# A change to a kernel

A Trainium2 kernel in raw Bass. Each change is traced through the code before it is run; then its result is given, and at the end why.

## The inputs

From the reference program:

~~~python
kernel_name = 'mk_gnn_resnorm_d4_gnn_r64_7b1b7d'
~~~

The reference program's inputs, by name, type and shape:

~~~text
x: float32 [50000, 128]
src: int32 [12500]
dst: int32 [12500]
edge_attr_128: float32 [12500, 128]
edge_weight: float32 [12500]
L0_gnn_W_conv: float32 [128, 128]
L0_gnn_b_conv: float32 [128]
L0_gnn_W_aggr: float32 [256, 128]
L0_gnn_b_aggr: float32 [128]
L1_gnn_weight: float32 [128, 128]
L1_gnn_bias: float32 [128]
L2_gnn_u: float32 [1, 128]
L2_gnn_W1: float32 [256, 128]
L2_gnn_b1: float32 [128]
L2_gnn_g1: float32 [128]
L2_gnn_be1: float32 [128]
L2_gnn_W2: float32 [256, 128]
L2_gnn_b2: float32 [128]
L2_gnn_g2: float32 [128]
L2_gnn_be2: float32 [128]
L3_gnn_W: float32 [128, 128]
L3_gnn_b: float32 [128]
~~~

## The kernel

This version passes the check below. Parts that the changes do not touch are left out, as marked.

~~~python
import numpy as np
import concourse.bass as bass
from concourse import mybir
from contextlib import ExitStack
P = 128
D = 128
G = 7
NODES, EDGES = 50000, 12500
NT = 392
NG = NT // G
NPAD = P * NT
ET = 98
EG = ET // G
EPAD = ET * P
LASTROWS = EDGES - (ET - 1) * P
CW = 132
ZERO_ROW = EPAD - 1
NOWHERE = 100000.0
LN_EPS, BN_EPS = 1e-5, 1e-4
SEED = float(0x5F3759DF)
NEWTON = 3
ROUND = float(3 << 22)
class Step:
    def __init__(self, sem, lead=0, base=0):
        self.sem, self.lead, self.base = sem, lead, base
    def done(self, q):
        return q + (1 + self.lead + self.base)
    def prev(self, q):
        return q + (self.lead + self.base)
    def prev2(self, q):
        return q + (self.lead + self.base - 1)
class Mark:
    def __init__(self, sem, at):
        self.sem, self.at = sem, at
    def passed(self, eng):
        eng.wait_ge(self.sem, self.at)
class Chain:
    def __init__(self, sem, per, base=0):
        self.sem, self.per, self.base = sem, per, base
    def at(self, q, j):
        return q * self.per + (self.base * self.per + j)
    def done(self, q):
        return self.at(q, self.per)
    def prev(self, q):
        return self.at(q, 0)
def build(nc, x, xT, edge_attr, dst1, src, weight, W_conv_T, b_conv, W_aggr, b_aggr, W_l1, b_l1,
          W1, b1, g1, be1, W2, b2, g2, be2, W3_T, b3, out):
    f32, i32, f16, bf16 = mybir.dt.float32, mybir.dt.int32, mybir.dt.float16, mybir.dt.bfloat16
    ALU = mybir.AluOpType
    ACT = mybir.ActivationFunctionType
    AX = mybir.AxisListType
    ctx = ExitStack()
    with ctx:
        def sb(name, shape, dt=f32):
            return ctx.enter_context(nc.sbuf_tensor(name, shape, dt))
        def sem(name):
            return ctx.enter_context(nc.semaphore(name))
        def step(name, lead=0):
            return Step(sem(name), lead)
        def dram(name, shape, dt=f32):
            return nc.dram_tensor(name, shape, dt, kind="Internal").ap()
        def scratch(i):
            return WK[:, i, :].rearrange("p (k f) -> p k f", k=G)
# ... lines 64 to 67 left out
        xd_dram = dram("xd_dram", (EG, P, G * D))
        zd_dram = dram("zd_dram", (EG, P, G * D))
        YS = sb("YS", [P, ET, D])
        Z = sb("Z", [P, ET, D])
        EQ = sb("EQ", [P, ET, P], bf16)
        WK = sb("WK", [P, 12, G * D])
        XM = sb("XM", [P, G, CW])
        PT = sb("PT", [P, 2, G, CW])
        GS = sb("GS", [P, 2, G, CW])
        ident = sb("ident", [P, P])
# ... lines 78 to 91 left out
        KD = sb("KD", [P, ET]); WE = sb("WE", [P, ET])
        NS = sb("NS", [P, ET]); ND = sb("ND", [P, ET]); RC = sb("RC", [P, ET]); RCD = sb("RCD", [P, ET])
        REP = sb("REP", [P, ET]); REAL = sb("REAL", [P, ET])
        SRCI = sb("SRCI", [P, ET], i32); DSTI = sb("DSTI", [P, ET], i32)
        POSI = sb("POSI", [P, ET], i32); OUTI = sb("OUTI", [P, ET], i32)
        IX = sb("IX", [P, 2, G], i32)
        MASK = sb("MASK", [P, NT])
        Cmat = sb("Cmat", [P, ET])
        REPI = sb("REPI", [P, 1], i32)
        FR = sb("FR", [P, CW]); LR = sb("LR", [P, CW])
        ZH = sb("ZH", [P, 512], f16)
# ... lines 103 to 105 left out
        RV, RS, RT, NB = (sb(name, [P, 4 * G]) for name in ("RV", "RS", "RT", "NB"))
        ST = sb("ST", [P, 4, G, 6])
        MV = sb("MV", [P, 4, G, 2])
        MVS, MV2, MV3, MVD = (MV[:, n, :, :] for n in range(4))
        acc = ctx.enter_context(nc.psum_tensor("acc", [P, 2, 512], f32))
        pX = ctx.enter_context(nc.psum_tensor("pX", [P, 1024], f32))
        pY = ctx.enter_context(nc.psum_tensor("pY", [P, 1024], f32))
        pZ = ctx.enter_context(nc.psum_tensor("pZ", [P, 1024], f32))
        pW = acc[:, :, :].rearrange("p a c -> p (a c)")
        EQF, M, WAT, AT2 = 6, 7, 8, 9
        def tiles(t):
            return t[:, 0:G * D].rearrange("p (k f) -> p k f", k=G)
        pXt, pYt, pZt, pWt = tiles(pX), tiles(pY), tiles(pZ), tiles(pW)
# ... lines 119 to 121 left out
        PD, TD, PS_, TS_ = (WK[:, 4, n * ET:(n + 1) * ET] for n in range(4))
        KP, KS = WK[:, 3, 256:256 + ET], WK[:, 3, 384:384 + ET]
        RR = RCD[:, :]
        LK = WK[:, 6, 0:2 * ET].rearrange("p (t c) -> p t c", c=2)
# ... lines 126 to 129 left out
        GM, GP = WK[:, 7, 0:D + 1], WK[:, 7, 256:256 + D]
        iota_i = WK[:, 5, 0:NT].bitcast(i32)
        iota_h = WK[:, 5, NT:NT + NT // 2].bitcast(f16)
        OHP = WK[:, 10, :].bitcast(f16)[:, 0:4 * P].rearrange("p (a b c) -> p a b c", a=2, b=2)
        OHT = WK[:, 11, :].bitcast(f16)[:, 0:4 * NT].rearrange("p (a b c) -> p a b c", a=2, b=2)
# ... lines 135 to 142 left out
        def marks(name, n):
            s_ = sem(name)
            return [Mark(s_, m + 1) for m in range(n)]
# ... lines 146 to 161 left out
        def edge_steps(*names):
            out_ = {}
            for k in names:
                if k not in edge_sems:
                    edge_sems[k], counted[k] = sem("edges_" + k), 0
                out_[k] = Step(edge_sems[k], 1 if k in ("raw", "y", "s", "eaT", "T", "z") else 0, counted[k])
                counted[k] += EG
            return out_
        xs = edge_steps("ix", "T", "aT", "mm", "raw", "ys")
# ... lines 171 to 173 left out
        d1 = edge_steps("ix", "T", "aT", "mm", "c", "rc", "nd", "y", "sq", "sqrt", "r", "x1", "a", "s", "bn", "ag", "sqrt2", "r2", "x2")
# ... lines 175 to 179 left out
        gathered = [sem("gathered0"), sem("gathered1")]
        s2_ea = [sem("edge_features0"), sem("edge_features1")]
        bn_v, bn_t, bn_done, bn_b, bn_a = (bn_v1, bn_v2), (bn_t1, bn_t2), (bn_done1, bn_done2), (bn_b1, bn_b2), (bn_a1, bn_a2)
        d1_p, d1_st = sem("d1_sums"), sem("d1_stored")
# ... lines 184 to 188 left out
        CHAIN = 7 + 3 * NEWTON
# ... lines 190 to 195 left out
        def wait(eng, st, value):
            eng.wait_ge(st.sem if isinstance(st, (Step, Chain)) else st, value)
        def hold(eng):
            eng.sem_inc(carried, 1)
        def over(t):
            return t.unsqueeze(1).broadcast_to([P, G, D])
        def span(q):
            return bass.ds(q * G, G)
        def each_group(eng, body):
            with eng.Fori(0, EG // 2 - 1) as i:
                for u in (0, 1):
                    body(i * 2 + u, i, u, True)
            for u in (0, 1):
                body(EG - 2 + u, EG // 2 - 1, u, u == 0)
        @block.sync
        def _(sp):
# ... lines 212 to 224 left out
            def p1_load(q, u):
                wait(sp, p1["mm"], p1["mm"].prev2(q))
                sp.dma_start(WK[:, u, :], xT[bass.ds(q, 1), :, :].rearrange("a p c -> p (a c)")).then_inc(p1_x[u], 16)
            def p1_store(q, u):
                wait(sp, p1["x2"], p1["x2"].done(q))
                sp.dma_start(x2_dram[bass.ds(q, 1), :, :].rearrange("a p c -> p (a c)"), WK[:, 4 + u, :]).then_inc(p1_st[u], 16)
            def table_view(n, q, width):
                return table[n].rearrange("(t p) w -> p t w", p=P)[:, span(q), 0:width]
            def agg_store(n, q, i, u, width):
                a = n * EG + q
                wait(sp, ag["p"], ag["p"].done(a))
                sp.dma_start(table_view(n, q, width), PT[:, u, :, 0:width]).then_inc(ag_st[u], 16)
            def boundary(n, width):
                half = (n + 1) * EG // 2 * 16
                sp.wait_ge(ag_st[0], half)
                sp.wait_ge(ag_st[1], half)
                if n:
                    sp.wait_ge(bd_sc, 16 * n)
                t = table[n].rearrange("(t p) w -> t p w", p=P)
                sp.dma_start(FR[0:ET, 0:width], t[:, 0, :]).then_inc(bd_l, 16)
                sp.dma_start(LR[0:ET, 0:width], t[:, P - 1, :]).then_inc(bd_l, 16)
            def load_bias(n):
                sp.dma_start(parts_dram[n:n + 1, :, :], parts).then_inc(bias_st, 16)
                sp.wait_ge(bias_st, 16 * (n + 1))
                sp.dma_start(bias3[0:3, :], parts_dram[n, :, :]).then_inc(bias_l, 16)
# ... lines 250 to 252 left out
            for n in (0, 1, 2):
                sp.dma_start(x2_dram[NG + n, :, :].rearrange("p (k f) -> p k f", k=G), XM[:, :, 0:D]).then_inc(zgroup, 16)
            sp.wait_ge(zgroup, 48)
            tab_ready.passed(sp)
# ... lines 257 to 260 left out
            with sp.Fori(0, EG // 2) as i:
                for u in (0, 1):
                    q = i * 2 + u
                    wait(sp, eq_built, eq_built.prev2(q))
                    sp.dma_start(WK[:, 10 + u, :].bitcast(i32),
                                 dst1[bass.ds(q * (G * P) + 1, G * P)].rearrange("(a n) -> a n", a=1).broadcast_to([P, G * P]))\
# ... lines 267 to 279 left out
                    p1_load(q + (2 * EG + 2), u)
                    p1_store(q + 2 * EG, u)
                    agg_store(1, q, i, u, D)
            boundary(1, D)
            with sp.Fori(0, EG // 2) as i:
                for u in (0, 1):
                    q = i * 2 + u
                    wait(sp, s2["eaT"], s2["eaT"].prev2(q))
                    sp.dma_start(scratch(10 + u), edge_attr.rearrange("(t p) f -> p t f", p=P)[:, span(q), :]).then_inc(s2_ea[u], 16)
                    p1_load(q + (3 * EG + 2), u)
                    p1_store(q + 3 * EG, u)
            sp.wait_ge(bd_sc, 32)
            wait(sp, p1["gram"], p1["gram"].prev(NG))
            for u in (0, 1):
                sp.wait_ge(p1_x[u], 16 * (NG // 2 + 1))
            with sp.Fori(0, EG // 2) as i:
                for u in (0, 1):
                    q = i * 2 + u
                    wait(sp, d1["s"], d1["s"].prev(q))
                    sp.dma_start(XM[:, :, :], table_view(0, q, CW)).then_inc(d1_p, 16)
                    sp.dma_start(scratch(1), table_view(1, q, D)).then_inc(d1_p, 16)
                    agg_store(2, q, i, u, D)
                    wait(sp, d1["x2"], d1["x2"].done(q))
                    sp.dma_start(xd_dram[bass.ds(q, 1), :, :].rearrange("a p c -> p (a c)"), WK[:, 3, :]).then_inc(d1_st, 16)
            boundary(2, D)
            sp.wait_ge(d1_st, 16 * EG)
            sp.wait_ge(bd_sc, 48)
            with sp.Fori(0, EG // 2) as i:
                for u in (0, 1):
                    q = i * 2 + u
                    wait(sp, d2["T"], d2["T"].prev2(q))
                    sp.dma_start(WK[:, u, :], xd_dram[bass.ds(q, 1), :, :].rearrange("a p c -> p (a c)")).then_inc(d2_x[u], 16)
                    wait(sp, d2["z"], d2["z"].prev2(q))
                    sp.dma_start(scratch(3 + u), table_view(2, q, D)).then_inc(d2_p[u], 16)
                    wait(sp, d2["z"], d2["z"].done(q))
                    sp.dma_start(zd_dram[bass.ds(q, 1), :, :].rearrange("a p c -> p (a c)"), WK[:, 5 if u == 0 else 10, :]).then_inc(d2_st[u], 16)
            def p2_load(q, u):
                wait(sp, p2["t"], p2["t"].prev2(q))
                sp.dma_start(WK[:, u, :], x2_dram[bass.ds(q, 1), :, :].rearrange("a p c -> p (a c)")).then_inc(p2_x[u], 16)
            def p2_store(q, u):
                wait(sp, p2["o"], p2["o"].done(q))
                sp.dma_start(out.rearrange("(p t) f -> p t f", p=P)[:, span(q), :], GS[:, u, :, 0:D]).then_inc(p2_st[u], 16)
            sp.wait_ge(p1_st[0], 16 * NG // 2)
            sp.wait_ge(p1_st[1], 16 * NG // 2)
# ... lines 324 to 340 left out
            with sp.Fori(0, EG // 2) as i:
                for u in (0, 1):
                    q = i * 2 + u
                    wait(sp, d3["u2"], d3["u2"].prev(q))
                    sp.dma_start(WK[:, 6, :], xd_dram[bass.ds(q, 1), :, :].rearrange("a p c -> p (a c)")).then_inc(d3_l, 16)
                    sp.dma_start(WK[:, 7, :], zd_dram[bass.ds(q, 1), :, :].rearrange("a p c -> p (a c)")).then_inc(d3_l, 16)
                    sp.dma_start(scratch(8), table_view(3, q, D)).then_inc(d3_l, 16)
                    for n in range(3):
                        r = q * 3 + (EG + n)
# ... lines 350 to 358 left out
        def _(pool):
            pool.memset(ident[:, :], 0.0).then_inc(glink, 1)
            pool.memset(tri, 1.0).then_inc(glink, 1)
            pool.iota(iota_i, [[1, NT]], base=0, channel_multiplier=0).then_inc(consts, 1)
# ... lines 363 to 366 left out
            pool.affine_select(out=tri, in_=tri, compare_op=ALU.is_gt, fill=0.0,
                               base=0, pattern=[[1, P]], channel_multiplier=-1).then_inc(consts, 1)
            def gather_group(q, u, ix, index, rows_of, width):
                hold(pool)
                pool.tensor_copy(IX[:, u, :], index[:, span(q)]).then_inc(ix.sem, 1)
                wait(pool, ix, ix.done(q))
                hold(pool)
                for k in range(G):
                    pool.indirect_dma_start(GS[:, u, k, 0:width], None, rows_of,
                                            bass.IndirectOffsetOnAxis(ap=IX[:, u, k:k + 1], axis=0)).then_inc(gathered[u], 16)
            idx_ready.passed(pool)
            with pool.Fori(0, EG // 2) as i:
                for u in (0, 1):
                    q = i * 2 + u
                    wait(pool, xs["raw"], xs["raw"].prev2(q))
                    gather_group(q, u, xs["ix"], SRCI, x, D)
            cmask0.passed(pool)
            pool.affine_select(out=Cmat[0:ET, :], in_=Cmat[0:ET, :], compare_op=ALU.is_gt, fill=0.0,
                               base=0, pattern=[[-1, ET]], channel_multiplier=1).then_inc(cmask.sem, 1)
            tab_ready.passed(pool)
            pool.affine_select(out=MASK[:, :], in_=MASK[:, :], compare_op=ALU.is_gt, fill=0.0,
                               base=NODES, pattern=[[-1, NT]], channel_multiplier=-NT).then_inc(mask1.sem, 1)
            pool.wait_ge(tab_stored, 16)
            with pool.Fori(0, EG // 2) as i:
                for u in (0, 1):
                    q = i * 2 + u
                    wait(pool, lk_use, lk_use.prev2(q))
                    gather_group(q, u, lk["ix"], SRCI, lookup_dram, 2)
            def scatter_boundary(n, width):
                pool.wait_ge(bd_r, n + 1)
                pool.indirect_dma_start(table[n], bass.IndirectOffsetOnAxis(ap=REPI[0:ET, 0:1], axis=0), LR[0:ET, 0:width], None,
                                        bounds_check=EPAD - 1, oob_is_err=False).then_inc(bd_sc, 16)
                pool.wait_ge(bd_sc, 16 * (n + 1))
            ns_ready.passed(pool)
            scatter_boundary(0, CW)
            with pool.Fori(0, EG // 2) as i:
                for u in (0, 1):
                    q = i * 2 + u
                    wait(pool, s1["y"], s1["y"].prev2(q))
                    gather_group(q, u, s1["ix"], POSI, table[0], CW)
            scatter_boundary(1, D)
            with pool.Fori(0, EG // 2) as i:
                for u in (0, 1):
                    q = i * 2 + u
                    wait(pool, s2["s"], s2["s"].prev2(q))
                    gather_group(q, u, s2["ix"], POSI, table[1], D)
            wait(pool, s2["s"], s2["s"].prev(EG))
            with pool.Fori(0, EG // 2) as i:
                for u in (0, 1):
                    q = i * 2 + u
                    wait(pool, d1["T"], d1["T"].prev2(q))
                    gather_group(q, u, d1["ix"], DSTI, x, D)
                    bn_done1.passed(pool)
                    wait(pool, h1["s1"], h1["s1"].prev(q))
                    pool.tensor_tensor(scratch(9), Z[:, span(q), :], over(bn1B[:, 0, :]), ALU.mult).then_inc(h1["v1"].sem, 1)
                    wait(pool, h1["v1"], h1["v1"].done(q))
                    pool.tensor_tensor(scratch(9), scratch(9), over(bn1B[:, 1, :]), ALU.add).then_inc(h1["v"].sem, 1)
            scatter_boundary(2, D)
            wait(pool, d1["T"], d1["T"].prev(EG))
            with pool.Fori(0, EG // 2) as i:
                for u in (0, 1):
                    q = i * 2 + u
                    wait(pool, s4["z"], s4["z"].prev2(q))
                    gather_group(q, u, s4["ix"], POSI, table[2], D)
            def p2_add(q, u):
                wait(pool, p2["exp"], p2["exp"].done(q))
                pool.tensor_tensor(scratch(3), scratch(3), scratch(u), ALU.add).then_inc(p2["t"].sem, 1)
# ... lines 434 to 438 left out
            with pool.Fori(0, EG // 2) as i:
                for u in (0, 1):
                    q = i * 2 + u
                    wait(pool, s5["s1"], s5["s1"].prev(q))
                    pool.tensor_tensor(scratch(9), Z[:, span(q), :], over(bn2B[:, 0, :]), ALU.mult).then_inc(s5["v1"].sem, 1)
                    wait(pool, s5["v1"], s5["v1"].done(q))
                    pool.tensor_tensor(scratch(9), scratch(9), over(bn2B[:, 1, :]), ALU.add).then_inc(s5["v"].sem, 1)
                    p2_add(q + 2, u)
            scatter_boundary(3, D)
            with pool.Fori(0, EG // 2) as i:
                for u in (0, 1):
# ... lines 450 to 457 left out
                    wait(pool, d3["u"], d3["u"].done(q))
                    pool.tensor_tensor(XM[:, :, 0:D], XM[:, :, 0:D], scratch(8), ALU.add).then_inc(d3["u2"].sem, 1)
                    p2_add(r + 4, u)
            pool.wait_ge(p2_st[0], 16 * NG // 2)
# ... lines 462 to 468 left out
        def _(pe):
            mm = pe.matmul
            def bias_first(to):
                for a, b in ((0, 4), (4, G)):
                    mm(to[:, a * D:b * D].rearrange("p (k f) -> p k f", f=D), ones3[0:3, :],
                       bias3[0:3, :].unsqueeze(1).broadcast_to([3, b - a, D]), start=True, stop=False, skip_group_check=True)
            for st in (ohmm, p1["mm"], s2["eaT"], xs["T"], d2["T"]):
                pe.sem_inc(st.sem, 1)
            pe.wait_ge(s_wts, 16 * 19)
            mm(pX[:, 0:D], wk_a[:, 0:D], wk_a[:, D:2 * D], start=True, stop=True)
            mm(pY[0:1, 0:D], bconv[:, 0:1], wk_a[:, D:2 * D], start=True, stop=True).then_inc(comp_mm.sem, 1)
            pe.wait_ge(consts, 4)
            keys_f.passed(pe)
            for a in range(4):
                last = pe.transpose(pZ[:, a * ET:(a + 1) * ET], kt[:, a, :], ident[0:ET, 0:ET])
            last.then_inc(keys_T.sem, 1)
            lk_diag.passed(pe)
            mm(pY[0:ET, 512:512 + ET], ones[0:ET, 0:ET], wk_b[0:ET, 0:ET], start=True, stop=True).then_inc(lk_mm.sem, 1)
            comp_ready.passed(pe)
            zeros.passed(pe)
            pe.wait_ge(bias_l, 16)
            for a in (0, 1):
                mm(acc[:, a, 0:NT], ZH[:, 0:P], ZH[:, 0:NT], start=True, stop=False, skip_group_check=True)
            with pe.Fori(0, EG // 2) as i:
                for u in (0, 1):
                    q = i * 2 + u
                    for k in range(G):
                        t = q * G + k
                        v = (u * G + k) % 2
                        wait(pe, oh, oh.done(t))
                        mm(acc[:, 0, 0:NT], OHP[:, v, 0, :], OHT[:, v, 0, :], start=False, stop=False, skip_group_check=True)
                        mm(acc[:, 1, 0:NT], OHP[:, v, 1, :], OHT[:, v, 1, :], start=False, stop=False, skip_group_check=True)\
                            .then_inc(ohmm.sem, 1)
                    wait(pe, gathered[u], i * (16 * G) + (0 * 8 * G * EG + 16 * G))
                    wait(pe, xs["aT"], xs["aT"].prev(q))
                    for k in range(G):
                        last = pe.transpose(pYt[:, k, :], GS[:, u, k, 0:D], ident[:, :])
                    last.then_inc(xs["T"].sem, 1)
                    wait(pe, xs["ys"], xs["ys"].prev(q))
                    wait(pe, xs["aT"], xs["aT"].done(q))
                    bias_first(pZ)
                    for k in range(G):
                        last = mm(pZt[:, k, :], scratch(WAT)[:, k, :], wM[:, :], start=False, stop=True, skip_group_check=True)
                    last.then_inc(xs["mm"].sem, 1)
            for a in (0, 1):
                last = mm(acc[:, a, 0:NT], ZH[:, 0:P], ZH[:, 0:NT], start=False, stop=True, skip_group_check=True)
            last.then_inc(ohmm.sem, 1)
            rowtot.passed(pe)
            mm(pY[:, 0:1], tri, cum[:, NT - 1:NT], start=True, stop=True).then_inc(rowoff.sem, 1)
            def p1_mm(q, h, u):
                wait(pe, p1_x[u], h * 16 + 16)
                wait(pe, p1["s"], p1["s"].prev(q))
                bias_first(pX)
                for k in range(G):
                    last = mm(pXt[:, k, :], WK[:, u, k * P:(k + 1) * P], wM[:, :], start=False, stop=True, skip_group_check=True)
                last.then_inc(p1["mm"].sem, 1)
            def p1_gram(q):
                wait(pe, p1["xm"], p1["xm"].done(q))
                for k in range(G):
                    last = mm(acc[:, 0, 0:D + 1], XM[:, k, 0:D], XM[:, k, 0:D + 1], start=False, stop=False, skip_group_check=True)
                last.then_inc(p1["gram"].sem, 1)
            def p1_next(n, q, i, u):
                p1_mm(q + (n * EG + 1), i + (n * (EG // 2) + u), 1 - u)
            def p1_group(n, q, i, u):
                p1_next(n, q, i, u)
                p1_gram(q + n * EG)
            def agg_sums(n, q):
                a = q + n * EG
                wait(pe, ag["eqf"], ag["eqf"].done(a))
                wait(pe, ag["aT"], ag["aT"].prev(a))
                wait(pe, ag["m"], ag["m"].done(a))
                for k in range(G):
                    last = mm(pYt[:, k, :], scratch(M)[:, k, :], scratch(EQF)[:, k, :], start=True, stop=True)
                last.then_inc(ag["mmT"].sem, 1)
            def agg_product(n, q, w):
                a = q + n * EG
                wait(pe, ag["p"], ag["p"].prev(a))
                wait(pe, ag["aT"], ag["aT"].done(a))
                for k in range(G):
                    last = mm(pZt[:, k, :], scratch(WAT)[:, k, :], w[:, :], start=True, stop=True)
                last.then_inc(ag["mmP"].sem, 1)
            def agg(n, q, w):
                agg_sums(n, q)
                agg_product(n, q, w)
            def boundary(n, width):
                pe.wait_ge(bd_l, 32 * (n + 1))
                if n == 0:
                    cmask.passed(pe)
                wait(pe, ag["p"], ag["p"].prev((n + 1) * EG))
                mm(pZ[0:ET, 0:width], Cmat[0:ET, :], FR[0:ET, 0:width], start=True, stop=True).then_inc(bd_mm, 1)
# ... lines 559 to 565 left out
            def agg_and_p1(n, w):
                def body(q, i, u, more):
                    agg_sums(n, q)
                    if more:
                        p1_mm(q + ((n + 1) * EG + 2), i + ((n + 1) * (EG // 2) + 1), u)
                    agg_product(n, q, w)
                    if more:
                        p1_gram(q + ((n + 1) * EG + 1))
                p1_mm((n + 1) * EG + 1, (n + 1) * (EG // 2), 1)
                p1_gram((n + 1) * EG)
                each_group(pe, body)
# ... lines 577 to 612 left out
            def d1_products(q, i, u):
                wait(pe, gathered[u], i * (16 * G) + (4 * 8 * G * EG + 16 * G))
                wait(pe, d1["y"], d1["y"].prev(q))
                for k in range(G):
                    last = pe.transpose(pXt[:, k, :], GS[:, u, k, 0:D], ident[:, :])
                last.then_inc(d1["T"].sem, 1)
                wait(pe, d1["aT"], d1["aT"].done(q))
                bias_first(pX)
                for k in range(G):
                    last = mm(pXt[:, k, :], scratch(2)[:, k, :], wM[:, :], start=False, stop=True, skip_group_check=True)
                last.then_inc(d1["mm"].sem, 1)
            def loop_f(q, i, u, more):
                agg(2, q, w2b)
                if more:
                    d1_products(q + 1, i + u, 1 - u)
# ... lines 628 to 638 left out
                    last.then_inc(d2["T"].sem, 1)
# ... lines 640 to 643 left out
                    last.then_inc(s4["T"].sem, 1)
# ... lines 645 to 667 left out
            def p2_transpose(q, h, u):
                wait(pe, p2_x[u], h * 16 + 16)
                wait(pe, p2["xT"], p2["xT"].prev(q))
                for k in range(G):
                    last = pe.transpose(pXt[:, k, :], scratch(u)[:, k, :], ident[:, :])
                last.then_inc(p2["T"].sem, 1)
            def p2_product(q):
                wait(pe, p2["s"], p2["s"].prev(q))
                wait(pe, p2["xT"], p2["xT"].done(q))
                bias_first(pW)
                for k in range(G):
                    last = mm(pWt[:, k, :], scratch(2)[:, k, :], w2s[:, :], start=False, stop=True, skip_group_check=True)
                last.then_inc(p2["mm"].sem, 1)
            def p2_group(q, h, u):
                p2_transpose(q + 2, h, u)
                p2_product(q + 2)
# ... lines 684 to 687 left out
            p2_product(1)
            def loop_h(q, i, u, more):
                if more:
                    p2_transpose(q + 3, i + (1 + u), 1 - u)
                agg_sums(3, q)
                if more:
                    p2_product(q + 3)
                agg_product(3, q, w3)
# ... lines 696 to 705 left out
        def _(act):
            A = act.activation
            def square_sums(src_t, junk, ss, st):
                for k in range(G):
                    last = A(junk[:, k, 0:D], src_t[:, k, :], ACT.Square, accum_out=ss[:, k:k + 1])
                last.then_inc(st.sem, 1)
            def p1_first(q, u):
                wait(act, p1["xm"], p1["xm"].prev2(q))
                wait(act, p1["mm"], p1["mm"].done(q))
                hold(act)
                square_sums(pXt, scratch(2 + u), SS1, p1["sq"])
                wait(act, p1["sq"], p1["sq"].done(q))
                wait(act, p1["r"], p1["r"].prev(q))
                hold(act)
                A(SD1, SS1, ACT.Sqrt, bias=eps_ln[:, 0:1], scale=1.0 / D).then_inc(p1["sqrt"].sem, 1)
            def p1_second(q, u):
                wait(act, p1["gram"], p1["gram"].prev(q))
                wait(act, p1["s"], p1["s"].done(q))
                hold(act)
                square_sums(scratch(2 + u), XM, SS2, p1["sq2"])
                wait(act, p1["sq2"], p1["sq2"].done(q))
                wait(act, p1["r2"], p1["r2"].prev(q))
                hold(act)
                A(SD2, SS2, ACT.Sqrt, bias=eps_ln[:, 0:1], scale=1.0 / D).then_inc(p1["sqrt2"].sem, 1)
            def agg_eq(n, q):
                a = q + n * EG
                wait(act, ag["mmT"], ag["mmT"].prev(a))
                hold(act)
                A(scratch(EQF), EQ[:, span(q), :], ACT.Copy).then_inc(ag["eqf"].sem, 1)
            def agg_sums(n, q):
                a = q + n * EG
                wait(act, ag["mmP"], ag["mmP"].prev(a))
                wait(act, ag["mmT"], ag["mmT"].done(a))
                hold(act)
                A(scratch(WAT), pYt, ACT.Copy).then_inc(ag["aT"].sem, 1)
            def agg_rows(n, q, i, u):
                a = q + n * EG
                wait(act, ag_st[u], (i + n * (EG // 2)) * 16)
                wait(act, ag["mmP"], ag["mmP"].done(a))
                if n == 0:
                    wait(act, ag["cnt"], ag["cnt"].done(a))
                hold(act)
                A(PT[:, u, :, 0:D], pZt, ACT.Copy).then_inc(ag["p"].sem, 1)
            def agg(n, q, i, u):
                agg_sums(n, q)
                agg_rows(n, q, i, u)
            for st in (xs["raw"], p2["o"]):
                act.sem_inc(st.sem, 1)
            with act.Fori(0, EG // 2) as i:
                for u in (0, 1):
                    q = i * 2 + u
                    wait(act, xs["mm"], xs["mm"].prev(q))
                    wait(act, xs["T"], xs["T"].done(q))
                    hold(act)
                    A(scratch(WAT), pYt, ACT.Copy).then_inc(xs["aT"].sem, 1)
                    wait(act, gathered[u], i * (16 * G) + (0 * 8 * G * EG + 16 * G))
                    hold(act)
                    A(Z[:, span(q), :], GS[:, u, :, 0:D], ACT.Copy).then_inc(xs["raw"].sem, 1)
                    wait(act, xs["mm"], xs["mm"].done(q))
                    hold(act)
                    A(YS[:, span(q), :], pZt, ACT.Copy).then_inc(xs["ys"].sem, 1)
            comp_ready.passed(act)
            act.wait_ge(tab_stored, 16)
            p1_first(0, 0)
            with act.Fori(0, EG // 2) as i:
                for u in (0, 1):
                    q = i * 2 + u
                    p1_second(q, u)
                    p1_first(q + 1, 1 - u)
            ns_in.passed(act)
            A(NS[:, :], RR, ACT.Sqrt).then_inc(ns_sq.sem, 1)
            ns_ready.passed(act)
            def loop_c(q, i, u, more):
                agg_sums(0, q)
                if more:
                    wait(act, ag["cnt"], ag["cnt"].done(q))
                    agg_eq(0, q + 1)
                    p1_second(q + (EG + 1), 1 - u)
                agg_rows(0, q, i, u)
                if more:
                    p1_first(q + (EG + 2), u)
            agg_eq(0, 0)
            p1_second(EG, 0)
            p1_first(EG + 1, 1)
            each_group(act, loop_c)
            def s1_degree(q):
                wait(act, s1["y"], s1["y"].prev(q))
                wait(act, s1["rc"], s1["rc"].done(q))
                hold(act)
                A(ND[:, span(q)], RC[:, span(q)], ACT.Sqrt).then_inc(s1["nd"].sem, 1)
            def s1_norm(q):
                wait(act, ag["mmT"], ag["mmT"].prev(q + EG))
                wait(act, s1["y"], s1["y"].done(q))
                hold(act)
                for k in range(G):
                    last = A(scratch(M)[:, k, :], YS[:, bass.ds(q * G + k, 1), :].rearrange("p a f -> p (a f)"), ACT.Square, accum_out=SS3[:, k:k + 1])
                last.then_inc(s1["sq"].sem, 1)
                wait(act, s1["r"], s1["r"].prev(q))
                wait(act, s1["sq"], s1["sq"].done(q))
                hold(act)
                A(SD3, SS3, ACT.Sqrt, bias=eps_ln[:, 0:1], scale=1.0 / D).then_inc(s1["sqrt"].sem, 1)
            def loop_d(q, i, u, more):
                if more:
                    p1_second(q + (2 * EG + 1), 1 - u)
                    s1_degree(q + 1)
                agg_sums(1, q)
                if more:
                    p1_first(q + (2 * EG + 2), u)
                agg_rows(1, q, i, u)
                if more:
                    agg_eq(1, q + 1)
                    s1_norm(q + 1)
# ... lines 818 to 823 left out
            with act.Fori(0, EG // 2) as i:
                for u in (0, 1):
# ... lines 826 to 833 left out
                    hold(act)
                    A(scratch(AT2), pYt, ACT.Copy).then_inc(s2["eaTc"].sem, 1)
                    p1_first(q + (3 * EG + 1), 1 - u)
                    wait(act, s2["x2"], s2["x2"].done(q))
                    hold(act)
                    A(YS[:, span(q), :], scratch(M), ACT.Copy).then_inc(s2["keep"].sem, 1)
                    wait(act, s2["xT"], s2["xT"].done(q))
                    hold(act)
                    A(scratch(WAT), pYt, ACT.Copy).then_inc(s2["xTc"].sem, 1)
                    wait(act, s2["z1"], s2["z1"].done(q))
                    wait(act, s2["stat"], s2["stat"].prev(q))
                    hold(act)
                    A(Z[:, span(q), :], pZt, ACT.Copy).then_inc(s2["zc"].sem, 1)
                    A(scratch(EQF), pZt, ACT.Square).then_inc(s2["sq"].sem, 1)
            bn_v[0].passed(act)
            A(rt[:, 3, :], rt[:, 2, :], ACT.Sqrt).then_inc(bn_a[0].sem, 1)
            bn_done[0].passed(act)
            def f_first(q):
                agg_eq(2, q)
                wait(act, h1["s1"], h1["s1"].prev(q))
                wait(act, h1["v"], h1["v"].done(q))
                hold(act)
                A(scratch(10), scratch(9), ACT.Exp).then_inc(h1["exp"].sem, 1)
                wait(act, d1["mm"], d1["mm"].prev(q))
                wait(act, d1["T"], d1["T"].done(q))
                hold(act)
                A(scratch(2), pXt, ACT.Copy).then_inc(d1["aT"].sem, 1)
            def loop_f(q, i, u, more):
                wait(act, d1["x1"], d1["x1"].prev(q))
                wait(act, d1["rc"], d1["rc"].done(q))
                hold(act)
                A(NDD, RCD[:, span(q)], ACT.Sqrt).then_inc(d1["nd"].sem, 1)
                agg_sums(2, q)
                wait(act, d1["y"], d1["y"].done(q))
                hold(act)
                square_sums(scratch(4), scratch(5), SS3, d1["sq"])
                wait(act, d1["sq"], d1["sq"].done(q))
                hold(act)
                A(SD3, SS3, ACT.Sqrt, bias=eps_ln[:, 0:1], scale=1.0 / D).then_inc(d1["sqrt"].sem, 1)
                agg_rows(2, q, i, u)
                if more:
                    f_first(q + 1)
                wait(act, d1["r2"], d1["r2"].prev(q))
                wait(act, d1["ag"], d1["ag"].done(q))
                hold(act)
                A(SD2, MVS[:, :, 1], ACT.Sqrt, bias=eps_ln[:, 0:1], scale=1.0).then_inc(d1["sqrt2"].sem, 1)
# ... lines 880 to 890 left out
                    A(scratch(2), pXt, ACT.Copy).then_inc(d2["aT"].sem, 1)
# ... lines 892 to 894 left out
                    A(scratch(WAT), pYt, ACT.Copy).then_inc(s4["aT"].sem, 1)
# ... lines 896 to 902 left out
            def p2_copy(q):
                wait(act, p2["mm"], p2["mm"].prev(q))
                wait(act, p2["T"], p2["T"].done(q))
                hold(act)
                A(scratch(2), pXt, ACT.Copy).then_inc(p2["xT"].sem, 1)
            def p2_exp(q):
                wait(act, p2["s"], p2["s"].prev(q))
                wait(act, p2["mm"], p2["mm"].done(q))
                hold(act)
                A(scratch(3), pWt, ACT.Relu, scale=-1.0).then_inc(p2["neg"].sem, 1)
                wait(act, p2["neg"], p2["neg"].done(q))
                hold(act)
                A(scratch(3), scratch(3), ACT.Exp, scale=-1.0).then_inc(p2["exp"].sem, 1)
            def p2_square(q, h, u):
                wait(act, p2_st[u], h * 16)
                wait(act, inv, inv.done(q))
                wait(act, p2["u"], p2["u"].done(q))
                hold(act)
                for k in range(G):
                    last = A(GS[:, u, k, 0:D], scratch(10 + u)[:, k, :], ACT.Square, bias=NB[:, G + k:G + k + 1], scale=1.0,
                             accum_out=SS1[:, k:k + 1])
                last.then_inc(p2["sq"].sem, 1)
            def norm_rows(out_, rows_, n, st):
                for k in range(G):
                    last = A(out_(k), rows_(k), ACT.Identity, bias=NB[:, n * G + k:n * G + k + 1], scale=RS[:, n * G + k:n * G + k + 1])
                last.then_inc(st.sem, 1)
            def p2_out(q, u):
                wait(act, p2["sq"], p2["sq"].done(q))
                wait(act, inv, inv.done(q + 1))
                hold(act)
                norm_rows(lambda k: GS[:, u, k, 0:D], lambda k: scratch(10 + u)[:, k, :], 2, p2["o"])
# ... lines 934 to 937 left out
            def s5_exp(q):
                wait(act, s5["s"], s5["s"].prev(q))
                wait(act, s5["v"], s5["v"].done(q))
                hold(act)
                A(XM[:, :, 0:D], scratch(9), ACT.Exp).then_inc(s5["exp"].sem, 1)
            def loop_h(q, i, u, more):
                if more:
                    p2_copy(q + 3)
                    s5_exp(q + 1)
                agg_sums(3, q)
                if more:
                    agg_eq(3, q + 1)
                    p2_square(q + 1, i + u, 1 - u)
                agg_rows(3, q, i, u)
                if more:
                    p2_exp(q + 3)
                    p2_out(q + 1, 1 - u)
# ... lines 955 to 979 left out
        def _(dve):
            chain = [0]
            def link(ins):
                chain[0] += 1
                ins.then_inc(vlink, 1)
                dve.wait_ge(vlink, chain[0])
            ts, tt, stt = dve.tensor_scalar, dve.tensor_tensor, dve.scalar_tensor_tensor
            def row(t, q, k):
                return t[:, bass.ds(q * G + k, 1), :].rearrange("p a f -> p (a f)")
            def col(t, q, k):
                return t[:, bass.ds(q * G + k, 1)]
# ... lines 991 to 1026 left out
            def split(row_):
                link(dve.tensor_copy(parts[:, 0, :], row_))
                link(tt(rest, row_, parts[:, 0, :], ALU.subtract))
                link(dve.tensor_copy(parts[:, 1, :], rest))
                link(tt(rest, rest, parts[:, 1, :], ALU.subtract))
                link(dve.tensor_copy(parts[:, 2, :], rest))
            def centre(w, rows_, scratch_col):
                link(dve.tensor_reduce(scratch_col, w, axis=AX.X, op=ALU.add))
                link(ts(scratch_col, scratch_col, 1.0 / D, None, ALU.mult))
                link(ts(w, w, scratch_col, None, ALU.subtract))
# ... lines 1037 to 1071 left out
            wait(dve, ohmm, ohmm.prev(ET + 1))
            wait(dve, xs["ys"], xs["ys"].prev(EG))
            dve.tensor_copy(degout, acc[:, 1, 0:NT])
            link(dve.tensor_copy(deg, acc[:, 0, 0:NT]))
# ... lines 1076 to 1089 left out
            def invert(st, q, r, sd, after):
                wait(dve, after, after.done(q))
                dve.reciprocal(r, sd).then_inc(st.sem, 1)
            def p1_first(q, u):
                wait(dve, p1["s"], p1["s"].prev(q))
                invert(p1["r"], q, R1, SD1, p1["sqrt"])
                wait(dve, p1["r"], p1["r"].done(q))
                for k in range(G):
                    last = stt(out=scratch(2 + u)[:, k, :], in0=pXt[:, k, :], scalar=R1[:, k:k + 1], in1=cB[:, :],
                               op0=ALU.mult, op1=ALU.add)
                last.then_inc(p1["s"].sem, 1)
            def p1_second(q, h, u):
                wait(dve, p1["xm"], p1["xm"].prev(q))
                invert(p1["r2"], q, R2, SD2, p1["sqrt2"])
                wait(dve, p1_st[u], h * 16)
                wait(dve, p1["r2"], p1["r2"].done(q))
                tt(RM, R2, MASK[:, span(q)], ALU.mult).then_inc(p1["rm"].sem, 1)
                for k in range(G):
                    last = ts(scratch(4 + u)[:, k, :], scratch(2 + u)[:, k, :], R2[:, k:k + 1], None, ALU.mult)
                last.then_inc(p1["x2"].sem, 1)
                wait(dve, p1["rm"], p1["rm"].done(q))
                hold(dve)
                dve.tensor_copy(XM[:, :, D], MASK[:, span(q)])
                for k in range(G):
                    last = ts(XM[:, k, 0:D], scratch(2 + u)[:, k, :], RM[:, k:k + 1], None, ALU.mult)
                last.then_inc(p1["xm"].sem, 1)
            def p1_this(n, q, i, u):
                p1_second(q + n * EG, i + n * (EG // 2), u)
            def p1_next(n, q, u):
                p1_first(q + (n * EG + 1), 1 - u)
            def p1_group(n, q, i, u):
                p1_this(n, q, i, u)
                p1_next(n, q, u)
            def boundary(n, width):
                dve.wait_ge(bd_mm, n + 1)
                tt(LR[0:ET, 0:width], LR[0:ET, 0:width], pZ[0:ET, 0:width], ALU.add).then_inc(bd_r, 1)
            p1_first(0, 0)
            with dve.Fori(0, EG // 2) as i:
                for u in (0, 1):
                    q = i * 2 + u
                    wait(dve, gathered[u], i * (16 * G) + (1 * 8 * G * EG + 16 * G))
                    hold(dve)
                    dve.tensor_copy(LK[:, span(q), :], GS[:, u, :, 0:2]).then_inc(lk_use.sem, 1)
                    wait(dve, rk_l[u], i * 16 + 16)
                    for k in range(G):
                        last = ts(row(EQ, q, k), WK[:, 10 + u, k * P:(k + 1) * P].bitcast(i32), col(KD, q, k), None, ALU.is_equal)
                    last.then_inc(eq_built.sem, 1)
                    p1_group(0, q, i, u)
            wait(dve, eq_built, eq_built.prev(EG))
            wait(dve, lk_use, lk_use.prev(EG))
            dve.memset(EQ[:, ET - 1, LASTROWS:P], 0.0)
            dve.tensor_copy(POSI[:, :], LK[:, :, 1])
            link(ts(RR, LK[:, :, 0], 1.0, None, ALU.max))
            link(dve.reciprocal(RR, RR))
            dve.sem_inc(ns_in.sem, 1)
            ns_sq.passed(dve)
            dve.sem_inc(ns_ready.sem, 1)
            with dve.Fori(0, EG // 2) as i:
                for u in (0, 1):
                    q = i * 2 + u
                    wait(dve, ag["mmT"], ag["mmT"].prev(q))
                    for k in range(G):
                        last = ts(scratch(M)[:, k, :], row(Z, q, k), col(NS, q, k), None, ALU.mult)
                    last.then_inc(ag["m"].sem, 1)
                    wait(dve, ag_st[u], i * 16)
                    wait(dve, ag["eqf"], ag["eqf"].done(q))
                    dve.tensor_reduce(PT[:, u, :, D], scratch(EQF), axis=AX.X, op=ALU.add).then_inc(ag["cnt"].sem, 1)
                    p1_group(1, q, i, u)
            boundary(0, CW)
            with dve.Fori(0, EG // 2) as i:
                for u in (0, 1):
                    q = i * 2 + u
                    wait(dve, gathered[u], i * (16 * G) + (2 * 8 * G * EG + 16 * G))
                    ts(CS, GS[:, u, :, D], 1.0, None, ALU.max).then_inc(s1["c"].sem, 1)
                    wait(dve, s1["c"], s1["c"].done(q))
                    hold(dve)
                    dve.reciprocal(RC[:, span(q)], CS).then_inc(s1["rc"].sem, 1)
                    p1_this(2, q, i, u)
                    wait(dve, s1["nd"], s1["nd"].done(q))
                    for k in range(G):
                        last = stt(out=row(YS, q, k), in0=GS[:, u, k, 0:D], scalar=col(ND, q, k), in1=row(YS, q, k),
                                   op0=ALU.mult, op1=ALU.add)
                    last.then_inc(s1["y"].sem, 1)
# ... lines 1173 to 1175 left out
                    wait(dve, s1["r"], s1["r"].done(q))
                    tt(RW, R3, NS[:, span(q)], ALU.mult).then_inc(s1["rw"].sem, 1)
                    wait(dve, s1["rw"], s1["rw"].done(q))
                    for k in range(G):
# ... lines 1180 to 1186 left out
            def stats(st_bn, st_ag, q, rows_, n):
                for k in range(G):
                    last = dve.bn_stats(ST[:, n, k, :], rows_(k))
                last.then_inc(st_bn.sem, 1)
                wait(dve, st_bn, st_bn.done(q))
                hold(dve)
                for k in range(G):
                    last = dve.bn_aggr(MV[:, n, k, :], ST[:, n, k, :])
                last.then_inc(st_ag.sem, 1)
# ... lines 1196 to 1202 left out
                def then(ins, last=False):
                    by = CHAIN - n[0] if last else 1
                    n[0] += by
                    ins.then_inc(inv.sem, by)
                    wait(dve, inv, inv.at(c, n[0]))
                def minus_mean(part):
                    return stt(out=NB[:, part], in0=mv[:, part, 0], scalar=-1.0, in1=RS[:, part], op0=ALU.mult, op1=ALU.mult)
# ... lines 1210 to 1225 left out
            def norm(out_, rows_, mean, r, st):
                for k in range(G):
                    last = ts(out_[:, k, :], rows_(k), mean[:, k, 0:1], r[:, k:k + 1], ALU.subtract, ALU.mult)
                last.then_inc(st.sem, 1)
            with dve.Fori(0, EG // 2) as i:
                for u in (0, 1):
                    q = i * 2 + u
                    wait(dve, gathered[u], i * (16 * G) + (3 * 8 * G * EG + 16 * G))
                    for k in range(G):
                        last = stt(out=GS[:, u, k, 0:D], in0=GS[:, u, k, 0:D], scalar=col(ND, q, k), in1=blB[:, :],
# ... lines 1236 to 1347 left out
            def p2_first(q, u):
                wait(dve, p2["t"], p2["t"].done(q))
                stt(out=scratch(4 + u), in0=pWt, scalar=0.0, in1=scratch(3), op0=ALU.max, op1=ALU.add).then_inc(p2["s"].sem, 1)
                wait(dve, p2["s"], p2["s"].done(q))
                stats(p2["bn"], p2["ag"], q, lambda k: scratch(4 + u)[:, k, :], 1)
            def p2_last(q, u):
                wait(dve, p2["o"], p2["o"].prev2(q))
                for k in range(G):
                    last = stt(out=scratch(10 + u)[:, k, :], in0=scratch(4 + u)[:, k, :], scalar=RS[:, G + k:G + k + 1], in1=b3B[:, :],
                               op0=ALU.mult, op1=ALU.add)
                last.then_inc(p2["u"].sem, 1)
            def p2_roots(q, a, b, *after):
                inverse_roots(q + 1, a, b, (p2["sq"], p2["sq"].done(q)), (p2["ag"], p2["ag"].done(q + 1)),
                              (p2["o"], p2["o"].prev(q)), (p2["u"], p2["u"].done(q)), *after)
# ... lines 1362 to 1407 left out
def kernel(x, src, dst, edge_attr_128, edge_weight, L0_gnn_W_conv, L0_gnn_b_conv, L0_gnn_W_aggr, L0_gnn_b_aggr,
# ... lines 1409 to 1434 left out
    aps = {k: nc.dram_tensor("in_" + k, v.shape, mybir.dt.from_np(v.dtype), kind="ExternalInput").ap() for k, v in ins.items()}
    out = nc.dram_tensor("out", (NPAD, D), mybir.dt.float32, kind="ExternalOutput").ap()
# ... lines 1437 to 1440 left out
~~~

## The check

Each version is built for the chip and then run in the instruction-level simulator with its race detector on. The run must end, and the outputs must be finite and agree with the reference within bounds. A version can fail by a data race, a semaphore race, a deadlock, NaN or inf, wrong values, a read of memory that it has not written, or a refusal by the build. The simulator fills memory that was never written with NaN and refuses most reads of bytes that still belong to an earlier tile. The race detector takes semaphore waits and drains, with what follows from them, as order. Queue order serves between TensorE's matmuls and transposes, except in the row-tile case below; on another engine it does not order a compute instruction's write after an earlier compute instruction's read, whatever the distance. It also counts as data races, when nothing orders them, two engines on one PSUM bank and 32-partition quadrant, reads included; two matmuls from different row tiles of one tiling mode into one bank and quadrant; and two Pool instructions in which different Q7 cores both read or both write the same 16 partitions, the cores being counted from each operand's start partition. A wait on an engine's compute instruction covers its earlier compute instructions. Most reads of SBUF or PSUM bytes last written under another tensor's name are refused, padding included.

## Change 1, to the kernel above

~~~diff
--- before.py
+++ after.py
@@ -292,15 +292,18 @@
             wait(sp, p1["gram"], p1["gram"].prev(NG))
             for u in (0, 1):
                 sp.wait_ge(p1_x[u], 16 * (NG // 2 + 1))
-            with sp.Fori(0, EG // 2) as i:
-                for u in (0, 1):
-                    q = i * 2 + u
-                    wait(sp, d1["s"], d1["s"].prev(q))
-                    sp.dma_start(XM[:, :, :], table_view(0, q, CW)).then_inc(d1_p, 16)
-                    sp.dma_start(scratch(1), table_view(1, q, D)).then_inc(d1_p, 16)
-                    agg_store(2, q, i, u, D)
-                    wait(sp, d1["x2"], d1["x2"].done(q))
-                    sp.dma_start(xd_dram[bass.ds(q, 1), :, :].rearrange("a p c -> p (a c)"), WK[:, 3, :]).then_inc(d1_st, 16)
+            def d1_load(q):
+                wait(sp, d1["s"], d1["s"].prev(q))
+                sp.dma_start(XM[:, :, :], table_view(0, q, CW)).then_inc(d1_p, 16)
+                sp.dma_start(scratch(1), table_view(1, q, D)).then_inc(d1_p, 16)
+            def loop_f(q, i, u, more):
+                agg_store(2, q, i, u, D)
+                if more:
+                    d1_load(q + 1)
+                wait(sp, d1["x2"], d1["x2"].done(q))
+                sp.dma_start(xd_dram[bass.ds(q, 1), :, :].rearrange("a p c -> p (a c)"), WK[:, 3, :]).then_inc(d1_st, 16)
+            d1_load(0)
+            each_group(sp, loop_f)
             boundary(2, D)
             sp.wait_ge(d1_st, 16 * EG)
             sp.wait_ge(bd_sc, 48)
@@ -379,6 +382,7 @@
                 for u in (0, 1):
                     q = i * 2 + u
                     wait(pool, xs["raw"], xs["raw"].prev2(q))
+                    wait(pool, xs["T"], xs["T"].prev2(q))
                     gather_group(q, u, xs["ix"], SRCI, x, D)
             cmask0.passed(pool)
             pool.affine_select(out=Cmat[0:ET, :], in_=Cmat[0:ET, :], compare_op=ALU.is_gt, fill=0.0,
@@ -492,6 +496,11 @@
             with pe.Fori(0, EG // 2) as i:
                 for u in (0, 1):
                     q = i * 2 + u
+                    wait(pe, gathered[u], i * (16 * G) + (0 * 8 * G * EG + 16 * G))
+                    wait(pe, xs["aT"], xs["aT"].prev(q))
+                    for k in range(G):
+                        last = pe.transpose(pYt[:, k, :], GS[:, u, k, 0:D], ident[:, :])
+                    last.then_inc(xs["T"].sem, 1)
                     for k in range(G):
                         t = q * G + k
                         v = (u * G + k) % 2
@@ -499,11 +508,6 @@
                         mm(acc[:, 0, 0:NT], OHP[:, v, 0, :], OHT[:, v, 0, :], start=False, stop=False, skip_group_check=True)
                         mm(acc[:, 1, 0:NT], OHP[:, v, 1, :], OHT[:, v, 1, :], start=False, stop=False, skip_group_check=True)\
                             .then_inc(ohmm.sem, 1)
-                    wait(pe, gathered[u], i * (16 * G) + (0 * 8 * G * EG + 16 * G))
-                    wait(pe, xs["aT"], xs["aT"].prev(q))
-                    for k in range(G):
-                        last = pe.transpose(pYt[:, k, :], GS[:, u, k, 0:D], ident[:, :])
-                    last.then_inc(xs["T"].sem, 1)
                     wait(pe, xs["ys"], xs["ys"].prev(q))
                     wait(pe, xs["aT"], xs["aT"].done(q))
                     bias_first(pZ)
@@ -754,13 +758,13 @@
             with act.Fori(0, EG // 2) as i:
                 for u in (0, 1):
                     q = i * 2 + u
+                    wait(act, gathered[u], i * (16 * G) + (0 * 8 * G * EG + 16 * G))
+                    hold(act)
+                    A(Z[:, span(q), :], GS[:, u, :, 0:D], ACT.Copy).then_inc(xs["raw"].sem, 1)
                     wait(act, xs["mm"], xs["mm"].prev(q))
                     wait(act, xs["T"], xs["T"].done(q))
                     hold(act)
                     A(scratch(WAT), pYt, ACT.Copy).then_inc(xs["aT"].sem, 1)
-                    wait(act, gathered[u], i * (16 * G) + (0 * 8 * G * EG + 16 * G))
-                    hold(act)
-                    A(Z[:, span(q), :], GS[:, u, :, 0:D], ACT.Copy).then_inc(xs["raw"].sem, 1)
                     wait(act, xs["mm"], xs["mm"].done(q))
                     hold(act)
                     A(YS[:, span(q), :], pZt, ACT.Copy).then_inc(xs["ys"].sem, 1)
@@ -776,11 +780,12 @@
             A(NS[:, :], RR, ACT.Sqrt).then_inc(ns_sq.sem, 1)
             ns_ready.passed(act)
             def loop_c(q, i, u, more):
+                if more:
+                    p1_second(q + (EG + 1), 1 - u)
                 agg_sums(0, q)
                 if more:
                     wait(act, ag["cnt"], ag["cnt"].done(q))
                     agg_eq(0, q + 1)
-                    p1_second(q + (EG + 1), 1 - u)
                 agg_rows(0, q, i, u)
                 if more:
                     p1_first(q + (EG + 2), u)
@@ -1147,6 +1152,7 @@
             with dve.Fori(0, EG // 2) as i:
                 for u in (0, 1):
                     q = i * 2 + u
+                    p1_this(1, q, i, u)
                     wait(dve, ag["mmT"], ag["mmT"].prev(q))
                     for k in range(G):
                         last = ts(scratch(M)[:, k, :], row(Z, q, k), col(NS, q, k), None, ALU.mult)
@@ -1154,7 +1160,7 @@
                     wait(dve, ag_st[u], i * 16)
                     wait(dve, ag["eqf"], ag["eqf"].done(q))
                     dve.tensor_reduce(PT[:, u, :, D], scratch(EQF), axis=AX.X, op=ALU.add).then_inc(ag["cnt"].sem, 1)
-                    p1_group(1, q, i, u)
+                    p1_next(1, q, u)
             boundary(0, CW)
             with dve.Fori(0, EG // 2) as i:
                 for u in (0, 1):
~~~

### Trace

1. The hunks, in order.
 - SP phase f: the loop over `XM`, `scratch(1)`, `PT` and `WK[:, 3, :]` becomes `d1_load(0)` plus `each_group(sp, loop_f)`. Load q+1 now goes before the x2 store of q. Semaphores: `d1["s"]`, `d1_p`, `ag["p"]`, `ag_st`, `d1["x2"]`, `d1_st`.
 - Pool first gather loop: one added wait on `xs["T"].prev2(q)`, guarding `GS[:, u]`.
 - PE first loop: the seven transposes into pY move ahead of the fourteen one-hot matmuls into acc.
 - ACT first loop: the copy into `Z` (`raw`) moves ahead of the copy into `scratch(WAT)` (`aT`).
 - ACT `loop_c`: `p1_second(q + (EG + 1), 1 - u)` moves to the top.
 - DVE phase c: `p1_group` is split; `p1_this` goes first and `p1_next` stays last.

2. SP trip counts. EG = 14, so `Fori(0, 6)` gives q = 0..11, then 12 (more true) and 13 (more false). Loads: `d1_load(0)`, then q+1 for q = 0..12, hence 0..13, each once. Stores to `xd_dram` and `agg_store` cover 0..13. `d1_st` still reaches 16*14, and `boundary(2, D)` waits for 21*16 per parity, 7 stores in each of three phases. Integer q goes into `bass.ds`, which ACT already does through `each_group`.

3. Can SP deadlock? At q = 0, `agg_store(2, 0)` waits for `ag["p"]` of 28+0. ACT issues it in `agg_rows` after `sqrt` of group 0, which needs `y` of group 0, which needs load 0; that was issued beforehand. `d1_load(1)` waits for s of group 0, a DVE step after x1. The x2 wait needs `sqrt2` on ACT, placed after `f_first(1)`. That asks for `h1["v"]` and `d1["T"]` of group 1 and `d1["mm"]` of group 0. PE's `d1_products` waits for `gathered`, `y.prev` and `aT`; Pool's gather 1 waits for `T.prev2`. None of these needs `d1_p` of group 1 or an SP action later than load 0. A middle trip, q = 6, has the same shape; q = 13 has no load. No cycle appears.

4. Does load q+1 overwrite live bytes? Formerly load q+1 also came behind x2 of q; now only `d1["s"].prev(q + 1)` and `p` of q precede it. With lead 1, prev(q+1) means s of group q is complete, and a wait on that instruction covers its engine's earlier ones. XM holds the table-0 sums and counts for c and y; `scratch(1)` holds the table-1 sums. The printed ACT steps read `scratch(4)`, `scratch(9)` and MVS, not XM or `scratch(1)`. The DVE body of d1 is left out, so whether bn or x2 reads the s result from `scratch(1)` or XM cannot be seen. The load's guard names s, which fits s being the last reader. A residual doubt stays.

5. Could `d1_p` be a semaphore race? The two loads of q add 32. Load q+1 is issued only after s of q, which depends on both sums and so follows the DVE wait for 32(q+1). The Trainium skill warns of two in-flight DMAs filling each other's counts across groups; here groups do not overlap, so that does not arise.

6. Pool wait value. `xs["T"]` has lead 1 and base 0, so prev2(q) = q. PE gives the lead by `pe.sem_inc(st.sem, 1)` in its opening list. q = 0 needs 0, q = 1 needs 1 (the lead), q = 2 needs 2 (transposes of group 0), q = 13 needs 13 (group 11). This is needed because `raw` no longer follows T on ACT. Both readers of `GS[:, u]`, PE and ACT, are now covered, and `gathered[u]` cannot rise for q+2 before both have passed their waits for q.

7. Does the lookup loop afterwards reuse GS safely? Its gather waits for `lk_use.prev2`, nothing of xs. Pool first passes `tab_ready` and `tab_stored`. The table derives from `deg`, read after `ohmm.prev(ET + 1)` and `xs["ys"].prev(EG)` on DVE. The final ohmm covers all transposes, and ys of 13 follows raw of 13 on ACT. Ordered.

8. PE and ACT first loop, q = 0: PE waits for gathered[0] ≥ 112 and aT ≥ 0, then transposes. ACT copies raw, waits for T, and copies aT. PE runs one-hot t = 0..6, waits for ys ≥ 0 and aT ≥ 1, and multiplies; ACT copies YS. q = 1: transposes wait for aT ≥ 1, so pY has been read; ACT's aT waits for mm ≥ 1, so `scratch(WAT)` has been read. q = 13 is alike. There is no cycle: raw needs only the gather, and the gather needs groups q-2. The transposes of one group do not accumulate with acc, which is a different bank.

9. Does the first transpose meet an unfinished read of pY? `mm(pY[0:ET, 512:512 + ET], ...)` put setup data in the second bank, and pYt covers columns 0..895. Formerly `oh.done(0)` to `oh.done(6)` stood between; now only `comp_ready`, `zeros`, `bias_l` and `gathered[0]` (hence `idx_ready`) do. The consumer of that product lies in left-out DVE lines. The same would apply to any earlier setup use of `WK[:, 8]`, now written by ACT before any one-hot is consumed. Where these reads fall relative to `comp_ready` cannot be read. DVE setup is linked one instruction after another where printed, and PE passes `comp_ready` and `zeros` after issuing the lookup product, which makes an earlier read plausible. It is open but no fault is shown.

10. Phase c, q = 0. Before the loops DVE has done `p1_first(14)`. ACT: eqf(0); sqrt2(14); `p1_first(15)` needs mm(15), whose PE wait is s(14), done. DVE: `p1_this(1, 0)` is `p1_second(14)`, giving xm(14); PE then runs gram(14). DVE: m(0), cnt(0) on eqf(0), then `p1_first(15)` on sqrt(15). ACT's moved `p1_second(15)` waits for gram(14) and s(15): both are available without aT(0). Then aT(0), cnt(0), eqf(1), p(0), `p1_first(16)`; mm(16) needs s(15).

11. Middle trip q = 6. ACT needs gram(20), which PE issues at the end of body 5 on xm(20), now at the top of DVE trip 6 on sqrt2(20) from ACT trip 5. It needs s(21) from the end of DVE trip 6, which needs eqf(6) and sqrt(21), both from ACT trip 5, and mmT(5). DVE's waits `p1_st` and `ag_st` concern groups two back, p(4) among them, finished in ACT trip 4. Last trip q = 13: ACT has no p1 part; `p1_first(28)` was issued at q = 12, so DVE's `p1_next(1, 13)` finds sqrt(28). No deadlock.

12. Data hazards of those moves. ACT's junk write to XM keeps `gram.prev`, and DVE's XM write still follows sqrt2. EQF keeps `cnt.done(q)` before `agg_eq(0, q + 1)`. M keeps `mmT.prev`; PT keeps `ag_st`. R2 and RM keep `xm.prev` and `rm.done`. `p1_second` on DVE writes WK 4 and 5, apart from EQF 6 and M 7. All guards travel inside the functions.

13. Weighing. No printed line shows a fault. The riskiest new access is the XM and `scratch(1)` load of q+1 ahead of x2, closed by `wait(sp, d1["s"], d1["s"].prev(q))` if s is the last reader. Next is the first transpose into pY, resting on `comp_ready`. If either guess about left-out lines fails, a data race comes first. The forecast is a pass.

Verdict before the run: it passes the check (chance of passing: 77 in 100).

### Result

The version failed with a data race.

~~~text
PsumBankConflict: PSUM bank conflict (core 0): PE WRITE(pY) and the earlier DVE READ(pY) both use PSUM bank 5, partitions 0-31, and nothing orders them: the earlier instruction is DVE instruction #58 and engine PE is only synchronized with DVE instructions through #57.
Prior Instruction I-5343 : DVE TensorScalarPtr wait:S[tensor_events]>=3 out=[dt.float32@Cmat_set:[[98, 98], [1, 98]]] in=[dt.float32@pY_set+512:[[1024, 98], [1, 98]], dt.float32@WK_set:[[10752, 98], [1, 1]]] op0=AluOpType.is_equal reverse0=False op1=AluOpType.bypass reverse1=False apply_transpose=False is_tensor_scalar_addr=False is_scalar_tensor_tensor=False is_tensor_tensor_scan=False negate_second_output=False  update:S[vector_events]++1
Current Instruction I-1717 :  PE Matmult out=[dt.float32@pY_set+512:[[1024, 128], [1, 128]]] in=[dt.float32@ident_set:[[128, 128], [1, 128]], dt.float32@GS_set+528:[[1848, 128], [1, 128]]] start_tensor_calc=True stop_tensor_calc=True is_transpose=True tile_size=(128, 128) tile_position=(0, 0) 
  Fil
~~~

## Trying a fix

Step 9 raised this case but left it open. DVE instruction #58 reads `pY` from column 512, the result of PE's lookup product, and writes `Cmat`. The current PE instruction is a transpose into `pY` at column 512, which is k = 4 of `pYt`, reading `GS` at 528 = 4 * 132. PE is synchronized only through DVE #57, so `comp_ready` and `zeros` do not cover #58. The message is cut at its end. Before the change, the `oh.done(t)` waits stood ahead of the transposes; moving those up removed the order. #58 likely precedes the one-hot loop on DVE. A repair must supply that order once: `oh.done(0)` before PE's loop keeps the transposes ahead of the matmuls and also likely covers any earlier setup uses of `scratch(WAT)`.

~~~diff
--- before.py
+++ after.py
@@ -494,4 +494,5 @@
             for a in (0, 1):
                 mm(acc[:, a, 0:NT], ZH[:, 0:P], ZH[:, 0:NT], start=True, stop=False, skip_group_check=True)
+            wait(pe, oh, oh.done(0))
             with pe.Fori(0, EG // 2) as i:
                 for u in (0, 1):
~~~

The wait for the first one-hot orders PE's transposes after the DVE setup ahead of it, #58 likely included. It cannot deadlock: in the passing kernel the same wait came first in PE's loop, before any gather or transpose. What stays open is a fault hidden behind this one: ACT's earlier write of `Z` against left-out setup aliases, or the SP load of `XM` and `scratch(1)` ahead of x2 against left-out DVE readers. Chance of passing: 80 in 100.

The patched version passed the check.

The check confirms that `oh.done(0)` orders the DVE read before PE's first transpose; the patched version was not run on a chip. It is a cure, since the order is real. It gives up only the first trip's freedom to transpose before the first one-hot is ready. That the read precedes that one-hot was a guess at left-out lines, which the pass bears out. No printed line shows another place to mend.

## Why change 1 failed

The deciding rule is from the check: two engines on one PSUM bank and 32-partition quadrant, reads included, need an order between them. In the passing kernel the seven `wait(pe, oh, oh.done(t))` of the first trip gave it, because a wait on a DVE compute instruction covers the earlier compute instructions. The columns overlap too: the read takes columns 512 to 609 of `pY` and the transpose writes 512 to 639, so without an order the transpose may also overwrite the product before it is read.

The Trainium skill's PSUM page states that such an overlap raises `PSUM_COLLISION` on trn2 and corrupts reads, so a chip would be harmed if the two overlapped in time; not run.

The trace in hindsight. Step 9 found the right place and then let it go. It assumed that linked DVE setup together with `comp_ready` and `zeros` made "an earlier read plausible". Program order on DVE places the read somewhere; it does not place it before either mark.

The printed code gave the warning. PE issues the lookup product before `comp_ready.passed(pe)`, yet no printed line ties that mark to DVE's read of the product. `cmask0.passed(pool)` ahead of `affine_select(out=Cmat[0:ET, :], ...)` suggests that the DVE write of `Cmat` is covered by a mark of its own, and PE did not wait on it before the transposes. The removed protection was visible in the diff.

Step 13 ranked XM first and this second. Step 8's "a different bank" compares the transposes with acc only; the conflict lay inside pY itself. The patched version puts one `oh` wait back ahead of the loop and leaves the transposes where the change moved them.

To carry over. When an access to PSUM is moved ahead of waits, find the last earlier access, read or write, by each other engine to the same bank and quadrant, setup code included, and require an order that is shown to cover it. A mark that the other engine sets before that access does not cover it.
